# A change to a kernel

A Trainium2 kernel in Tile. Each change is traced through the code before it is run; then its result is given, and at the end why.

## The inputs

From the reference program:

~~~python
kernel_name = 'mk_conv_preact_d4_conv_nchw192_6d5073'
~~~

The reference program's inputs, by name, type and shape:

~~~text
x: float32 [2, 192, 96, 96]
L0_conv_w_reduce: float32 [180, 192]
L0_conv_b_reduce: float32 [180]
L0_conv_w_offset: float32 [360, 180]
L0_conv_b_offset: float32 [360]
L0_conv_w_dcnw: float32 [180, 180, 3, 3]
L0_conv_b_dcnw: float32 [180]
L0_conv_w_dcnh: float32 [180, 180, 3, 3]
L0_conv_b_dcnh: float32 [180]
L0_conv_w_expand: float32 [192, 180]
L0_conv_b_expand: float32 [192]
L0_conv_w_attn: float32 [2, 180]
L0_conv_b_attn: float32 [2]
L1_conv_merge_w: float32 [192, 192, 1, 1]
L1_conv_merge_b: float32 [192]
L2_conv_Wk: float32 [192, 192]
L2_conv_Wv: float32 [192, 192]
L2_conv_Wr: float32 [192, 192]
L2_conv_Wo: float32 [192, 192]
L2_conv_ln_g: float32 [192]
L2_conv_ln_b: float32 [192]
L2_conv_w_decay: float32 [192]
L2_conv_u: float32 [192]
L3_conv_W_in: float32 [768, 192]
L3_conv_conv_w: float32 [384, 1, 4]
L3_conv_conv_b: float32 [384]
L3_conv_W_x: float32 [44, 384]
L3_conv_W_dt: float32 [384, 12]
L3_conv_b_dt: float32 [384]
L3_conv_A_log: float32 [384, 16]
L3_conv_D: float32 [384]
L3_conv_W_out: float32 [192, 384]
~~~

## The kernel

This version passes the check below. Parts that the changes do not touch are left out, as marked.

~~~python
from contextlib import ExitStack
import concourse.bass as bass
from concourse import mybir
from concourse.masks import make_identity
F32 = mybir.dt.float32
I32 = mybir.dt.int32
AF = mybir.ActivationFunctionType
ALU = mybir.AluOpType
AX = mybir.AxisListType
PSUM = bass.MemoryType.PSUM
DRAM = bass.MemoryType.DRAM
B, C, H, W = 2, 192, 96, 96
HW = H * W
P = 128
CH = 96
CM, MH = 180, 90
G, CG, KK = 10, 18, 9
NS = 2 * G * KK
PITCH = 106
FRAME = 4
CW = 194
QW = 98
REACH = 3
PS = 5
WS = PS + 2 * REACH
WN = WS * WS
NPS = 20
PT = 5
LT = PT * PS * PS
SW = NPS * PS + 2
SR = PS + 2
N512 = HW // 512
KCH = -(-G * KK * CG // P)
EPS = 1e-5
DI, NST, DTR = 384, 16, 12
ND = DI // P
def rows_of(ap, n):
    return bass.AP(ap.tensor, ap.offset, [[0, n], [1, ap.size()]])
def halves(ap):
    return ap.rearrange("(k p) t -> p k t", k=2)
class Net:
    def __init__(self, tc, ctx, ins):
        self.tc, self.nc, self.ins = tc, tc.nc, ins
        nc = self.nc
        self.const = ctx.enter_context(tc.tile_pool(name="const", bufs=1))
        self.dram = ctx.enter_context(tc.tile_pool(name="dram", bufs=1, space=DRAM))
# ... lines 47 to 51 left out
    def load(self, name, shape, src=None, pool=None):
        t = (pool or self.const).tile(shape, F32, name=f"sb_{name}")
        self.nc.sync.dma_start(out=t, in_=self.ins[name] if src is None else src)
        return t
# ... lines 56 to 59 left out
    def gn(self, layer, b, stats):
# ... lines 61 to 63 left out
        with tc.tile_pool(name=f"gn{layer}{b}", bufs=1) as sm, tc.tile_pool(
            name=f"gnp{layer}{b}", bufs=1, space=PSUM
        ) as ps:
# ... lines 67 to 69 left out
            pm = ps.tile([CH, 2], F32, name="pm")
# ... lines 71 to 73 left out
            d = sm.tile([CH, 2], F32, name="d")
            nc.vector.tensor_tensor(d, mv[:, :, 0], mean, ALU.subtract)
            nc.vector.tensor_tensor(d, d, d, ALU.mult)
            nc.vector.tensor_tensor(d, d, mv[:, :, 1], ALU.add)
            pv = ps.tile([CH, 2], F32, name="pv")
            nc.tensor.matmul(pv, self.gmat, d, start=True, stop=True)
            sd = sm.tile([CH, 2], F32, name="sd")
            nc.scalar.activation(sd, pv, AF.Sqrt, bias=self.eps[:CH])
# ... lines 82 to 89 left out
    def stats_of(self, src, layer):
        nc, tc = self.nc, self.tc
        out = []
        with tc.tile_pool(name=f"st{layer}", bufs=3) as sb:
            for b in range(B):
                stats = self.new_stats(layer, b)
                for n in range(0, N512, 3):
                    xt = sb.tile([CH, 2, 3 * 512], F32, name="xt")
                    nc.sync.dma_start(
                        out=xt, in_=halves(src[b])[:, :, n * 512 : (n + 3) * 512]
# ... lines 100 to 104 left out
                            )
                out.append(stats)
        return out
    def layer0(self, x, out):
        nc, tc, ins = self.nc, self.tc, self.ins
        stats = self.stats_of(x, 0)
        new = [self.new_stats(1, b) for b in range(B)]
        with ExitStack() as ctx:
            wp = ctx.enter_context(tc.tile_pool(name="w0", bufs=1))
            xr_d, xp_d, f_d = [], [], []
            for b in range(B):
                xr_d.append(self.dram.tile([CM, HW], F32, name=f"xr_d{b}"))
                xp_d.append(self.dram.tile([PITCH, PITCH, CW], F32, name=f"xp_d{b}"))
                f_d.append(self.dram.tile([2, CM, HW], F32, name=f"f_d{b}"))
            with tc.tile_pool(name="wr0", bufs=1) as wr:
                wred = self.load_halves("w_red", CM, wr)
                bred = self.load("b_red", [MH, 2], pool=wr)
                bredbc = self.load("b_red_row", [CH, CM], rows_of(ins["b_red_row"], CH), wr)
                zero = wr.tile([PITCH, 6 * CW], F32, name="zero")
                nc.vector.memset(zero, 0.0)
                for b in range(B):
# ... lines 126 to 150 stand in the diff
    def reduce0(self, b, x, gn, wred, bred, bredbc, zero, xr_d, xp_d):
        nc, tc = self.nc, self.tc
        R = 4
        T = R * W
        F = FRAME
        end = PITCH - F - W
        with tc.tile_pool(name=f"r0{b}", bufs=3) as sb, tc.tile_pool(
            name=f"r0p{b}", bufs=2, space=PSUM
        ) as ps:
            for y in (*range(F), *range(F + H, PITCH)):
                nc.scalar.dma_start(out=xp_d[y], in_=zero[:, :CW])
            nc.scalar.dma_start(
                out=xp_d[F : F + H, :F, :].rearrange("y x c -> y (x c)"), in_=zero[:H, : F * CW]
            )
            nc.scalar.dma_start(
                out=xp_d[F : F + H, F + W :, :].rearrange("y x c -> y (x c)"),
                in_=zero[:H, : end * CW],
            )
            for r in range(0, H, R):
                xt = sb.tile([CH, 2, T], F32, name="xt")
                nc.sync.dma_start(out=xt, in_=halves(x[b])[:, :, r * W : r * W + T])
# ... lines 172 to 174 left out
                xr = sb.tile([MH, 2, T], F32, name="xr")
                for m in range(2):
                    pr = ps.tile([MH, T], F32, name="pr")
                    for k in range(2):
                        nc.tensor.matmul(
                            pr, wred[:, k, m * MH : (m + 1) * MH], xn[:, k], start=k == 0, stop=k == 1
                        )
                    nc.scalar.activation(xr[:, m], pr, AF.Identity, bias=bred[:, m : m + 1])
                nc.sync.dma_start(
                    out=xr_d.rearrange("(k p) t -> p k t", k=2)[:, :, r * W : r * W + T], in_=xr
                )
                xk = sb.tile([W, R, CW], F32, name="xk")
                nc.gpsimd.memset(xk[:, :, CM:], 0.0)
                for i in range(R):
                    pk = ps.tile([W, CM], F32, name="pk")
                    for k in range(2):
                        nc.tensor.matmul(
                            pk, xn[:, k, i * W : (i + 1) * W], wred[:, k], start=k == 0, stop=k == 1
                        )
                    nc.vector.tensor_tensor(xk[:, i, :CM], pk, bredbc, ALU.add)
                nc.scalar.dma_start(
                    out=xp_d[F + r : F + r + R, F : F + W, :].rearrange("y x c -> x y c"), in_=xk
                )
# ... lines 198 to 215 stand in the diff
                lane,
                pattern=[[0, 1]],
                base=0,
                channel_multiplier=1,
# ... lines 220 to 226 stand in the diff
                    nc.vector.tensor_scalar(ge, v, float(step * i), None, ALU.is_ge)
                    nc.vector.tensor_tensor(out, out, ge, ALU.add)
            patch = tmp.tile([P, 1], F32, name="patch")
            count(patch, lane, PS * PS, PT + 1, 0.0)
            rest = tmp.tile([P, 1], F32, name="rest")
            nc.vector.scalar_tensor_tensor(
                rest, patch, float(-PS * PS), lane, ALU.mult, ALU.add
            )
            row = tmp.tile([P, 1], F32, name="row")
            count(row, rest, PS, PS, 0.0)
            nc.vector.scalar_tensor_tensor(
                place[:, 1:2], row, float(-PS), rest, ALU.mult, ALU.add
# ... lines 239 to 245 stand in the diff
        wd = wn.tile([P, 2, KK, 2, CM], F32, name="wd")
        wl = wn.tile([P, KK, CM], F32, name="wl")
        nc.gpsimd.memset(wd, 0.0)
        nc.gpsimd.memset(wl, 0.0)
        for cv in range(2):
            src = ins["w_dcn"][cv].rearrange("(g t c) o -> g c t o", g=G, t=KK)
            for g in range(G):
                at = g % 4 * 32
                if g < 8:
                    dst = wd[at : at + CG, cv, :, g // 4, :]
                else:
                    at += cv * 64
# ... lines 258 to 280 stand in the diff
                nc.gpsimd.memset(xs[:, :, :, 2 + W :], 0.0)
                if r0:
                    nc.gpsimd.memset(xs[:, :, :r0, 2 : 2 + W], 0.0)
                if r0 + n < SR:
                    nc.gpsimd.memset(xs[:, :, r0 + n :, 2 : 2 + W], 0.0)
                for k in range(2):
                    nc.sync.dma_start(
                        out=xs[:, k, r0 : r0 + n, 2 : 2 + W],
                        in_=xr_d[k * MH : (k + 1) * MH, lo * W : hi * W].rearrange(
                            "p (y x) -> p y x", x=W
                        ),
                    )
                return xs
            def shifted(ap, t, c0, n):
                ky, kx = t // 3, t % 3
                return ap[..., 2 - ky : 2 - ky + PS, c0 + 2 - kx : c0 + 2 - kx + n * PS].rearrange(
                    "p i (a j) -> p a i j", j=PS
                )
            def offsets(xs):
                ot = s1.tile([P, 5, NPS * PS * PS], F32, name="ot")
                for h in range(5):
                    n = min(2, KK - 2 * h)
                    pt = pst.tile([P, NPS * PS * PS], F32, name="pt")
                    for k in range(2):
# ... lines 305 to 311 stand in the diff
                                tile_position=(0, e * 64),
# ... lines 313 to 331 stand in the diff
                        if e < 2
                        else po[:LT, lo : lo + 40].unsqueeze(1),
# ... lines 334 to 378 stand in the diff
                    for q in range(m):
                        nc.tensor.transpose(
                            pt[:WN, q], sp[:LT, q0 + q], self.ident[:LT, :LT]
# ... lines 382 to 509 stand in the diff
            wp = ctx.enter_context(tc.tile_pool(name=f"w0f{b}", bufs=1))
            sb = ctx.enter_context(tc.tile_pool(name=f"d0{b}", bufs=1))
            pso = ctx.enter_context(tc.tile_pool(name=f"d0o{b}", bufs=1, space=PSUM))
            pst = ctx.enter_context(tc.tile_pool(name=f"d0t{b}", bufs=2, space=PSUM))
            psf = ctx.enter_context(tc.tile_pool(name=f"d0f{b}", bufs=2, space=PSUM))
            quad_d = self.dram.tile([QW * QW * G, 4 * CG], F32, name=f"quad_d{b}")
            woff = self.load(
                "w_off", [MH, 2, 2 * NS], ins["w_off"].rearrange("(k p) o -> p k o", k=2), wp
            )
            base = self.load("b_off", [P, 2 * NS], rows_of(ins["b_off"], P), wp)
            taps = self.load("c_taps", [P, 2 * NS], rows_of(ins["c_taps"], P), wp)
            nc.vector.tensor_tensor(base, base, taps, ALU.add)
            groups = self.load("c_groups", [P, NS], rows_of(ins["c_groups"], P), wp)
            wd = wp.tile([P, 2, KCH, CM], F32, name="wd")
            full = (KCH - 1) * P
            for cv in range(2):
                src = ins["w_dcn"][cv]
                nc.sync.dma_start(
                    out=wd[:, cv, : KCH - 1, :],
                    in_=src[:full].rearrange("(i p) o -> p i o", p=P),
                )
# ... lines 531 to 536 stand in the diff
                q = sb.tile([QW, 4, G, CG], F32, name="q")
                for i in range(2):
                    nc.sync.dma_start(
                        out=q[:, 2 * i : 2 * i + 2].rearrange("x j g c -> x j (g c)"),
                        in_=bass.AP(
                            xp_d.tensor,
                            xp_d.offset + ((i + corner) * PITCH + corner) * CW + y * (PITCH * CW),
                            [[CW, QW], [CW, 2], [1, CM]],
                        ),
                    )
                t = sb.tile([QW, G, 4, CG], F32, name="t")
                nc.vector.tensor_copy(t, q.rearrange("x k g c -> x g k c"))
                nc.sync.dma_start(
                    out=quad_d[bass.ds(y * (QW * G), QW * G)].rearrange("(x g) c -> x (g c)", g=G),
                    in_=t.rearrange("x g k c -> x (g k c)"),
                )
            with tc.For_i(0, HW // P, 1) as ti:
                xr = sb.tile([MH, 2, P], F32, name="xr")
                nc.sync.dma_start(
                    out=xr,
                    in_=xr_d.rearrange("(k p) t -> p k t", k=2)[:, :, bass.ds(ti * P, P)],
                )
                place = sb.tile([P, 2, 1], F32, name="place")
                nc.sync.dma_start(out=place, in_=ins["c_place"][:, :, bass.ds(ti, 1)])
                po = pso.tile([P, 2, NS], F32, name="po")
                pof = po.rearrange("p a s -> p (a s)")
                for k in range(2):
                    nc.tensor.matmul(pof, xr[:, k], woff[:, k], start=k == 0, stop=k == 1)
                pos = sb.tile([P, 2 * NS], F32, name="pos")
                for a in range(2):
                    nc.vector.scalar_tensor_tensor(
                        pos[:, a * NS : (a + 1) * NS],
                        po[:, a],
                        place[:, a],
                        base[:, a * NS : (a + 1) * NS],
# ... lines 572 to 574 left out
                nc.vector.tensor_scalar(pos, pos, 0.0, float(W + 1), ALU.max, ALU.min)
                whole = sb.tile([P, 2 * NS], I32, name="whole")
                nc.vector.tensor_copy(whole, pos)
                lo = sb.tile([P, 2, NS], F32, name="lo")
                lof = lo.rearrange("p a s -> p (a s)")
                nc.vector.tensor_copy(lof, whole)
                over = sb.tile([P, 2 * NS], F32, name="over")
                nc.vector.tensor_tensor(over, lof, pos, ALU.is_gt)
                nc.vector.tensor_tensor(lof, lof, over, ALU.subtract)
                d = sb.tile([P, 2, 2, NS], F32, name="d")
                nc.vector.tensor_tensor(
                    d[:, :, 1], pos.rearrange("p (a s) -> p a s", a=2), lo, ALU.subtract
                )
                nc.vector.tensor_scalar(d[:, :, 0], d[:, :, 1], -1.0, 1.0, ALU.mult, ALU.add)
                wt = sb.tile([P, 2, 2, NS], F32, name="wt")
# ... lines 590 to 600 left out
                idx = sb.tile([P, NS], I32, name="idx")
                nc.vector.scalar_tensor_tensor(idx, row, float(G), groups, ALU.mult, ALU.add)
                for cv in range(2):
                    g = sb.tile([P, S, 4 * CG], F32, name="g")
# ... lines 605 to 613 left out
                    w4 = wt.rearrange("p i j s -> p s (i j)")[:, cv * S : (cv + 1) * S]
                    nc.vector.tensor_tensor(
                        g4, g4, w4.unsqueeze(3).to_broadcast([P, S, 4, CG]), ALU.mult
# ... lines 617 to 620 left out
                    val = sb.tile([P, S, CG], F32, name="val")
                    nc.vector.tensor_tensor(val, g4[:, :, 0], g4[:, :, 1], ALU.add)
                    vf = val.rearrange("p s c -> p (s c)")
                    vT = sb.tile([P, KCH, P], F32, name="vT")
                    size = [min(P, S * CG - i * P) for i in range(KCH)]
                    for i0 in range(0, KCH, 4):
                        pt = pst.tile([P, 4, P], F32, name="pt")
                        n = min(4, KCH - i0)
                        for i in range(n):
                            c = size[i0 + i]
                            nc.tensor.transpose(
                                pt[:c, i, :], vf[:, (i0 + i) * P : (i0 + i) * P + c], self.ident
                            )
                        c = size[i0]
                        nc.scalar.copy(vT[:c, i0 : i0 + n, :], pt[:c, :n, :])
                    pf = psf.tile([MH, 2, P], F32, name="pf")
                    for m in range(2):
                        for i in range(KCH):
                            nc.tensor.matmul(
                                pf[:, m],
                                wd[: size[i], cv, i, m * MH : (m + 1) * MH],
                                vT[: size[i], i, :],
                                start=i == 0,
                                stop=i == KCH - 1,
                            )
                    f = sb.tile([MH, 2, P], F32, name="f")
                    for m in range(2):
                        nc.scalar.activation(
                            f[:, m], pf[:, m], AF.Identity, bias=bd[:, cv, m : m + 1]
                        )
# ... lines 651 to 662 stand in the diff
        with tc.tile_pool(name=f"e0{b}", bufs=3) as sb, tc.tile_pool(
            name=f"e0s{b}", bufs=1
        ) as sm, tc.tile_pool(name=f"e0p{b}", bufs=4, space=PSUM) as ps, tc.tile_pool(
# ... lines 666 to 674 stand in the diff
            )
            pl = pa.tile([CH, 2], F32, name="pl")
            for k in range(2):
                nc.tensor.matmul(pl, avg96[:, k], wat[:, k], start=k == 0, stop=k == 1)
            lg = sm.tile([CH, 2], F32, name="lg")
            nc.vector.tensor_tensor(lg, pl, bat, ALU.add)
            top = sm.tile([CH, 1], F32, name="top")
            nc.vector.tensor_tensor(top, lg[:, 0:1], lg[:, 1:2], ALU.max)
            nc.vector.tensor_scalar(lg, lg, top, None, ALU.subtract)
            nc.scalar.activation(lg, lg, AF.Exp)
            nc.vector.tensor_tensor(top, lg[:, 0:1], lg[:, 1:2], ALU.add)
            nc.vector.reciprocal(top, top)
            at = sm.tile([CH, 2], F32, name="at")
            nc.vector.tensor_scalar(at, lg, top, None, ALU.mult)
            for n in range(HW // T):
                cols = slice(n * T, (n + 1) * T)
                ft = sb.tile([MH, 2, 2, T], F32, name="ft")
                for cv in range(2):
                    nc.sync.dma_start(
                        out=ft[:, cv],
                        in_=f_d[cv].rearrange("(k p) t -> p k t", k=2)[:, :, cols],
                    )
                xt = sb.tile([CH, 2, T], F32, name="xt")
                nc.sync.dma_start(out=xt, in_=halves(x[b])[:, :, cols])
                mix = sb.tile([MH, 2, T], F32, name="mix")
                nc.scalar.activation(mix, ft[:, 1], AF.Copy, scale=at[:MH, 0:1])
                nc.vector.scalar_tensor_tensor(
                    mix, ft[:, 0], at[:MH, 1:2], mix, ALU.mult, ALU.add
                )
                y = sb.tile([CH, 2, T], F32, name="y")
                for m in range(2):
# ... lines 706 to 714 left out
                    nc.vector.scalar_tensor_tensor(
                        y[:, m], pe, bex[:, m : m + 1], xt[:, m], ALU.add, ALU.add
                    )
                    nc.vector.bn_stats(new[:, m, n, :], y[:, m])
                nc.scalar.dma_start(out=halves(out[b])[:, :, cols], in_=y)
    def layer1(self, x, out, stats):
        nc, tc = self.nc, self.tc
        R = 16
        T = R * W
        new = [self.new_stats(2, b) for b in range(B)]
        gns = [self.gn(1, b, stats[b]) for b in range(B)]
        with tc.tile_pool(name="w1", bufs=1) as wp, tc.tile_pool(
            name="l1", bufs=2
        ) as sb, tc.tile_pool(name="l1p", bufs=4, space=PSUM) as ps:
            wm = self.load_halves("w_merge", C, wp)
            bm = self.load("b_merge", [CH, 2], pool=wp)
            for b in range(B):
                for r in range(0, H, R):
                    lo, hi = max(r - 1, 0), min(r + R + 1, H)
# ... lines 734 to 767 left out
                    for i in range(T // 512):
                        cols = slice(i * 512, (i + 1) * 512)
# ... lines 770 to 794 left out
    def layer2(self, x, out, stats):
# ... lines 796 to 800 left out
        with ExitStack() as ctx:
            wp = ctx.enter_context(tc.tile_pool(name="w2", bufs=1))
            sb = ctx.enter_context(tc.tile_pool(name="l2", bufs=2))
            s1 = ctx.enter_context(tc.tile_pool(name="l2s", bufs=1))
            ps = ctx.enter_context(tc.tile_pool(name="l2p", bufs=4, space=PSUM))
            pn = ctx.enter_context(tc.tile_pool(name="l2n", bufs=1, space=PSUM))
            po = ctx.enter_context(tc.tile_pool(name="l2o", bufs=2, space=PSUM))
# ... lines 808 to 814 left out
            ones = wp.tile([CH, CH], F32, name="ones")
# ... lines 816 to 829 left out
            def wkv(m, xn, back, last):
# ... lines 831 to 857 left out
                b2 = sb.tile([CH, T], F32, name="b2")
# ... lines 859 to 883 left out
            def load(b, c):
                xt = sb.tile([CH, 2, T], F32, name="xt")
                nc.sync.dma_start(out=xt, in_=halves(x[b])[:, :, c * T : (c + 1) * T])
                xn = sb.tile([CH, 2, T], F32, name="xn")
                for k in range(2):
                    self.normalize(xn[:, k], xt[:, k], gns[b], k)
                return xt, xn
            def forward(b):
                last = [None, None]
# ... lines 893 to 899 left out
            def backward(b):
                last = [None, None]
                for c in reversed(range(NC)):
# ... lines 903 to 923 left out
                    for i in range(T // 512):
                        cols = slice(i * 512, (i + 1) * 512)
                        pm = pn.tile([CH, 512], F32, name="pm")
# ... lines 927 to 934 left out
                        pv = pn.tile([CH, 512], F32, name="pv")
# ... lines 936 to 971 left out
    def layer3(self, x, out, stats):
        nc, tc, ins = self.nc, self.tc, self.ins
        T = 768
        NH = 2
        TN = T // NH
        NC = HW // T
        gns = [self.gn(3, b, stats[b]) for b in range(B)]
        with ExitStack() as ctx:
            wp = ctx.enter_context(tc.tile_pool(name="w3", bufs=1))
            sb = ctx.enter_context(tc.tile_pool(name="l3", bufs=2))
            s1 = ctx.enter_context(tc.tile_pool(name="l3s", bufs=1))
            sc = ctx.enter_context(tc.tile_pool(name="l3c", bufs=3))
            dr = ctx.enter_context(tc.tile_pool(name="l3d", bufs=2, space=DRAM))
            ps = ctx.enter_context(tc.tile_pool(name="l3p", bufs=2, space=PSUM))
# ... lines 986 to 993 left out
            b2 = self.load("b_dt", [P, ND], pool=wp)
# ... lines 995 to 1002 left out
            def prepare(b, c):
# ... lines 1004 to 1008 left out
                us = sb.tile([P, ND, T], F32, name="us")
# ... lines 1010 to 1012 left out
                for d in range(ND):
                    xi = s1.tile([P, T + 3], F32, name="xi")
                    nc.scalar.copy(xi[:, 0:3], tail[:, d])
                    for j in range(2 * NH):
                        z, i = divmod(j, NH)
                        cols = slice(i * TN, (i + 1) * TN)
                        pe = ps.tile([P, TN], F32, name="pe")
                        at = z * DI + d * P
# ... lines 1021 to 1037 left out
                for i in range(NH):
                    cols = slice(i * TN, (i + 1) * TN)
# ... lines 1040 to 1053 left out
                for d in range(ND):
                    e = s1.tile([P, T], F32, name="e")
                    for i in range(NH):
                        cols = slice(i * TN, (i + 1) * TN)
# ... lines 1058 to 1073 left out
            def scan(c, n, got, acc):
                _, us, _, bc, dl, du = got
# ... lines 1076 to 1098 left out
            def finish(b, c, got, acc):
                xt, us, zs = got[:3]
                y = s1.tile([P, ND, T], F32, name="y")
                for d in range(ND):
                    for i in range(NH):
                        cols = slice(i * TN, (i + 1) * TN)
# ... lines 1105 to 1113 left out
                for i in range(NH):
                    cols = slice(i * TN, (i + 1) * TN)
# ... lines 1116 to 1130 left out
            got = prepare(*steps[0])
            for s, (b, c) in enumerate(steps):
# ... lines 1133 to 1139 left out
                got = then
def network(tc, ins, out):
    with ExitStack() as ctx:
        net = Net(tc, ctx, ins)
        x = ins["x"]
        xs = [net.dram.tile([B, C, HW], F32, name=f"x{i}_d") for i in range(1, 4)]
# ... lines 1146 to 1155 left out
    off = (2, G, KK, 2)
    place = np.arange(HW).reshape(-1, P).T
    tap = np.arange(2 * G * KK) % KK
    got = {
        "x": a["x"].reshape(B, C, HW),
        "w_red": l0["w_reduce"].T,
        "b_red": col(l0["b_reduce"], MH),
        "b_red_row": l0["b_reduce"],
        "w_off": l0["w_offset"].reshape(*off, CM).transpose(4, 3, 0, 1, 2).reshape(CM, 2 * NS),
# ... lines 1165 to 1208 left out
    ins = {
        k[3:]: nc.dram_tensor(k, v.shape, mybir.dt.from_np(v.dtype), kind="ExternalInput").ap()
        for k, v in arrays.items()
    }
# ... lines 1213 to 1217 left out
~~~

## The check

Each version is built for the chip and then run in the instruction-level simulator with its race detector on. The run must end, and the outputs must be finite and agree with the reference within bounds. A version can fail by a data race, a semaphore race, a deadlock, NaN or inf, wrong values, a read of memory that it has not written, or a refusal by the build. The simulator fills memory that was never written with NaN and refuses most reads of bytes that still belong to an earlier tile. Tile gives a tile its slot at its first write; tiles of one tag take their slots in the order in which the code first writes them, while other ready work may be reordered; a deadlock over slots is found when the kernel is built.

## Change 1, to the kernel above

~~~diff
--- before.py
+++ after.py
@@ -126,25 +126,25 @@
                     self.reduce0(
                         b, x, self.gn(0, b, stats[b]), wred, bred, bredbc, zero, xr_d[b], xp_d[b]
                     )
-            bd = self.load("b_dcn", [MH, 2, 2], pool=wp)
             far = wp.tile([1, B], I32, name="far")
-            sums = [wp.tile([MH, 2, 2, NPS], F32, name=f"sums{b}") for b in range(B)]
+            sums = [self.dram.tile([2, CM], F32, name=f"sums_d{b}") for b in range(B)]
             with tc.tile_pool(name="wn0", bufs=1) as wn:
                 con = self.near_constants(wn)
                 for b in range(B):
-                    self.near0(b, xr_d[b], xp_d[b], f_d[b], sums[b], far, con, bd)
+                    self.near0(b, xr_d[b], xp_d[b], f_d[b], sums[b], far, con)
             for b in range(B):
                 rv = nc.values_load(far[0:1, b : b + 1], min_val=0, max_val=1)
                 with tc.If(rv > 0):
-                    self.far0(b, xr_d[b], xp_d[b], f_d[b], sums[b], bd)
+                    self.far0(b, xr_d[b], xp_d[b], f_d[b], sums[b])
+            we = ctx.enter_context(tc.tile_pool(name="we0", bufs=1))
             wex = self.load(
-                "w_exp", [MH, 2, C], ins["w_exp"].rearrange("(k p) o -> p k o", k=2), wp
+                "w_exp", [MH, 2, C], ins["w_exp"].rearrange("(k p) o -> p k o", k=2), we
             )
-            bex = self.load("b_exp", [CH, 2], pool=wp)
+            bex = self.load("b_exp", [CH, 2], pool=we)
             wat = self.load(
-                "w_attn", [MH, 2, 2], ins["w_attn"].rearrange("(k p) o -> p k o", k=2), wp
+                "w_attn", [MH, 2, 2], ins["w_attn"].rearrange("(k p) o -> p k o", k=2), we
             )
-            bat = self.load("b_attn", [CH, 2], rows_of(ins["b_attn"], CH), wp)
+            bat = self.load("b_attn", [CH, 2], rows_of(ins["b_attn"], CH), we)
             for b in range(B):
                 self.expand0(b, x, out, f_d[b], sums[b], wex, bex, wat, bat, new[b])
         return new
@@ -198,18 +198,24 @@
     def near_constants(self, wn):
         nc, tc, ins = self.nc, self.tc, self.ins
         con = {}
-        woff = wn.tile([MH, 2, KK, 64], F32, name="woff")
+        woff = wn.tile([MH, 2, KK * 4 * G + 24], F32, name="woff")
         nc.vector.memset(woff, 0.0)
         with tc.tile_pool(name="wo0", bufs=1) as tmp:
             raw = self.load(
                 "w_off", [MH, 2, 2 * NS], ins["w_off"].rearrange("(k p) o -> p k o", k=2), tmp
             )
             for k in range(2):
-                nc.vector.tensor_copy(
-                    woff[:, k, :, : 4 * G], raw[:, k].rearrange("p (s t) -> p t s", t=KK)
-                )
+                for a in range(2):
+                    for cv in range(2):
+                        nc.vector.tensor_copy(
+                            woff[:, k, : KK * 4 * G].rearrange(
+                                "p (t a g c) -> p a c t g", t=KK, a=2, c=2
+                            )[:, a, cv],
+                            raw[:, k].rearrange("p (a c g t) -> p a c t g", a=2, c=2, t=KK)[
+                                :, a, cv
+                            ],
+                        )
         con["woff"] = woff
-        con["base"] = self.load("b_off", [P, 2 * NS], rows_of(ins["b_off"], P), wn)
         with tc.tile_pool(name="pl0", bufs=1) as tmp:
             lane = tmp.tile([P, 1], F32, name="lane")
             nc.gpsimd.iota(
@@ -220,7 +226,7 @@
                 allow_small_or_imprecise_dtypes=True,
             )
             ge = tmp.tile([P, 1], F32, name="ge")
-            place = wn.tile([P, 2], F32, name="place")
+            place = tmp.tile([P, 2], F32, name="place")
             def count(out, v, step, n, start):
                 nc.vector.memset(out, start)
                 for i in range(1, n):
@@ -239,7 +245,22 @@
             )
             nc.vector.tensor_scalar(place[:, 1:2], place[:, 1:2], float(REACH), None, ALU.add)
             nc.vector.tensor_scalar(place[:, 0:1], row, float(REACH), None, ALU.add)
-        con["place"] = place
+            raw = self.load("b_off", [P, 2 * NS], rows_of(ins["b_off"], P), tmp)
+            base = wn.tile([P, 2, NS], F32, name="base")
+            for a in range(2):
+                for cv in range(2):
+                    nc.vector.tensor_scalar(
+                        base[:, a].rearrange("p (g c t) -> p g c t", c=2, t=KK)[:, :, cv],
+                        raw.rearrange("p (a c g t) -> p a c g t", a=2, c=2, t=KK)[:, a, cv],
+                        place[:, a : a + 1],
+                        None,
+                        ALU.add,
+                    )
+        con["base"] = base.rearrange("p a s -> p (a s)")
+        step = wn.tile([P, WS], F32, name="step")
+        for w in range(WS):
+            nc.vector.memset(step[:, w : w + 1], float(w))
+        con["step"] = step
         ones = wn.tile([P, 1], F32, name="ones")
         nc.vector.memset(ones, 1.0)
         con["ones"] = ones
@@ -258,23 +279,34 @@
                     dst = wl[at : at + CG]
                 nc.sync.dma_start(out=dst, in_=src[g])
         con["wd"], con["wl"] = wd, wl
+        b1 = wn.tile([P, 2], F32, name="b1")
+        b2 = wn.tile([P, 1], F32, name="b2")
+        rest = CM - P
+        for cv in range(2):
+            src = ins["b_dcn"][:, cv]
+            nc.sync.dma_start(out=b1[:MH, cv : cv + 1], in_=src[:, 0:1])
+            nc.sync.dma_start(out=b1[MH:, cv : cv + 1], in_=src[: P - MH, 1:2])
+            nc.sync.dma_start(out=b2[cv * 64 : cv * 64 + rest], in_=src[P - MH :, 1:2])
+        con["b1"], con["b2"] = b1, b2
         return con
-    def near0(self, b, xr_d, xp_d, f_d, sums, far, con, bd):
+    def near0(self, b, xr_d, xp_d, f_d, sums, far, con):
         nc, tc = self.nc, self.tc
         with ExitStack() as ctx:
             sb = ctx.enter_context(tc.tile_pool(name=f"n0{b}", bufs=2))
             s1 = ctx.enter_context(tc.tile_pool(name=f"n0s{b}", bufs=1))
-            s3 = ctx.enter_context(tc.tile_pool(name=f"n0t{b}", bufs=3))
-            sv = ctx.enter_context(tc.tile_pool(name=f"n0v{b}", bufs=6))
-            pso = ctx.enter_context(tc.tile_pool(name=f"n0o{b}", bufs=1, space=PSUM))
+            ss = ctx.enter_context(tc.tile_pool(name=f"n0t{b}", bufs=5))
             pst = ctx.enter_context(tc.tile_pool(name=f"n0q{b}", bufs=3, space=PSUM))
+            s3 = ctx.enter_context(tc.tile_pool(name=f"n0u{b}", bufs=3))
             psv = ctx.enter_context(tc.tile_pool(name=f"n0w{b}", bufs=2, space=PSUM))
             psf = ctx.enter_context(tc.tile_pool(name=f"n0f{b}", bufs=1, space=PSUM))
-            most = s1.tile([P, 2 * NS], F32, name="most")
+            rest = CM - P
+            tot1 = s1.tile([P, 2, NPS], F32, name="tot1")
+            tot2 = s1.tile([P, NPS], F32, name="tot2")
+            most = s1.tile([P, 2, 4 * 2 * KK], F32, name="most")
             nc.vector.memset(most, 0.0)
             edge = FRAME - 1 - REACH
             def strip(i):
-                xs = sb.tile([MH, 2, SR, SW], F32, name="xs")
+                xs = s1.tile([MH, 2, SR, SW], F32, name="xs")
                 lo, hi = max(PS * i - 2, 0), min(PS * i + PS, H)
                 r0, n = lo - (PS * i - 2), hi - lo
                 nc.gpsimd.memset(xs[:, :, :, 0:2], 0.0)
@@ -305,7 +337,7 @@
                         for e in range(n):
                             nc.tensor.matmul(
                                 pt[e * 64 : e * 64 + 64],
-                                con["woff"][:, k, 2 * h + e],
+                                con["woff"][:, k, (2 * h + e) * 4 * G : (2 * h + e) * 4 * G + 64],
                                 shifted(xs[:, k], 2 * h + e, 0, NPS),
                                 start=k == 0,
                                 stop=k == 1,
@@ -313,19 +345,19 @@
                             )
                     nc.scalar.copy(ot[: n * 64, h], pt[: n * 64])
                 return ot
-            def hats(ot, j):
-                po = pso.tile([P, 512], F32, name="po")
+            def positions(ot, j):
+                po = pst.tile([P, 512], F32, name="pt")
                 for h in range(5):
                     n = 104 if h < 4 else 40
                     nc.tensor.transpose(
                         po[:LT, h * 104 : h * 104 + n], ot[:n, h, j * LT : (j + 1) * LT], self.ident[:n, :n]
                     )
-                off = sb.tile([P, 2 * NS], F32, name="off")
+                u = s3.tile([P, 2, NS], F32, name="u")
                 for e in range(3):
                     tap = slice(e, 8, 2) if e < 2 else slice(8, 9)
                     lo, n = (e * 64, 4) if e < 2 else (416, 1)
                     nc.vector.tensor_tensor(
-                        off[:LT].rearrange("p (s t) -> p t s", t=KK)[:, tap],
+                        u[:LT].rearrange("p a (s t) -> p t (a s)", t=KK)[:, tap],
                         po[:LT, : n * 104].rearrange("p (h w) -> p h w", w=104)[
                             :, :, lo : lo + 40
                         ]
@@ -334,45 +366,46 @@
                         con["base"][:LT].rearrange("p (s t) -> p t s", t=KK)[:, tap],
                         ALU.add,
                     )
-                u = sb.tile([P, 2 * NS], F32, name="u")
+                return u
+            def hats(u, g0, ng):
+                n = ng * 2 * KK
+                h = sb.tile([P, 2, 4 * 2 * KK, WS], F32, name="h")
+                hs = h[:LT, :, :n]
+                at = slice(g0 * 2 * KK, g0 * 2 * KK + n)
                 for a in range(2):
-                    nc.vector.tensor_scalar(
-                        u[:LT, a * NS : (a + 1) * NS],
-                        off[:LT, a * NS : (a + 1) * NS],
-                        con["place"][:LT, a : a + 1],
-                        None,
-                        ALU.add,
-                    )
-                h = s1.tile([P, WS, 2, NS], F32, name="h")
-                hf = h.rearrange("p w a s -> p w (a s)")
-                for w in range(WS):
-                    nc.vector.tensor_scalar(hf[:LT, w], u[:LT], float(w), None, ALU.subtract)
-                nc.scalar.activation(hf[:LT], hf[:LT], AF.Abs)
-                nc.vector.tensor_tensor(most[:LT], most[:LT], hf[:LT, WS // 2], ALU.max)
-                nc.scalar.activation(
-                    hf[:LT], hf[:LT], AF.Relu, bias=con["ones"][:LT], scale=-1.0
-                )
+                    nc.vector.tensor_tensor(
+                        hs[:, a],
+                        u[:LT, a, at].unsqueeze(2).to_broadcast([LT, n, WS]),
+                        con["step"][:LT].unsqueeze(1).to_broadcast([LT, n, WS]),
+                        ALU.subtract,
+                    )
+                    nc.scalar.activation(hs[:, a], hs[:, a], AF.Abs)
+                nc.vector.tensor_tensor(
+                    most[:LT, :, :n], most[:LT, :, :n], hs[..., WS // 2], ALU.max
+                )
+                for a in range(2):
+                    nc.scalar.activation(
+                        hs[:, a], hs[:, a], AF.Relu, bias=con["ones"][:LT], scale=-1.0
+                    )
                 return h
             def windows(i, j):
-                xw = sb.tile([P, PT, CW], F32, name="xw")
-                for a in range(PT):
+                xw = sb.tile([P, 2 * PT, CW], F32, name="xw")
+                for a in range(2 * PT):
                     y, x = PS * i + edge, PS * (j * PT + a) + edge
-                    nc.sync.dma_start(
-                        out=xw[:WN, a],
-                        in_=xp_d[y : y + WS, x : x + WS],
-                    )
+                    nc.sync.dma_start(out=xw[:WN, a], in_=xp_d[y : y + WS, x : x + WS])
                 return xw
-            def weigh(h, s0, n):
-                sp = s3.tile([P, 18, WN], F32, name="sp")
-                hy = h[:LT, :, 0, s0 : s0 + n].rearrange("p w s -> p s w")
-                hx = h[:LT, :, 1, s0 : s0 + n].rearrange("p w s -> p s w")
+            def weigh(h, g):
+                n = 2 * KK
+                sp = sb.tile([P, n, WN], F32, name="sp")
+                hy = h[:LT, 0, g * n : (g + 1) * n]
+                hx = h[:LT, 1, g * n : (g + 1) * n]
                 nc.vector.tensor_tensor(
-                    sp[:LT, :n].rearrange("p s (y x) -> p s y x", x=WS),
+                    sp[:LT].rearrange("p s (y x) -> p s y x", x=WS),
                     hy.unsqueeze(3).to_broadcast([LT, n, WS, WS]),
                     hx.unsqueeze(2).to_broadcast([LT, n, WS, WS]),
                     ALU.mult,
                 )
-                st = s3.tile([P, 18, LT], F32, name="st")
+                st = ss.tile([P, n, LT], F32, name="st")
                 for q0 in range(0, n, 4):
                     m = min(4, n - q0)
                     pt = pst.tile([P, 4, LT], F32, name="pt")
@@ -382,128 +415,122 @@
                         )
                     nc.scalar.copy(st[:WN, q0 : q0 + m], pt[:WN, :m])
                 return st
-            def sample(xw, sts, gs):
-                val = sv.tile([P, KK, PT, PS * PS], F32, name="val")
-                for a0 in range(0, PT, 2):
-                    m = min(2, PT - a0)
-                    pv = psv.tile([P, 2, 256], F32, name="pv")
-                    for a in range(m):
+            def sample(val, u, xw, j, g0):
+                ng = min(4, G - g0)
+                h = hats(u, g0, ng)
+                sts = [weigh(h, g) for g in range(ng)]
+                a = 0
+                while a < PT:
+                    m = 1 if len(sts) == 4 else min(2, PT - a)
+                    n = 2 * KK if len(sts) == 4 else KK
+                    w = n * PS * PS
+                    pv = psv.tile([P, 512], F32, name="pv")
+                    for e in range(m):
                         for q in range(4):
-                            st, at = sts[q]
+                            st = sts[q % len(sts)]
+                            g = g0 + q % len(sts)
+                            s0 = 0 if len(sts) == 4 else q // 2 * KK
+                            at = (a + e) * PS * PS
                             nc.tensor.matmul(
-                                pv[q * 32 : q * 32 + 32, a, : KK * PS * PS],
-                                xw[:WN, a0 + a, gs[q] * CG : gs[q] * CG + 32],
-                                st[
-                                    :WN,
-                                    at : at + KK,
-                                    (a0 + a) * PS * PS : (a0 + a + 1) * PS * PS,
-                                ],
+                                pv[q * 32 : q * 32 + 32, e * w : (e + 1) * w],
+                                xw[:WN, j * PT + a + e, g * CG : g * CG + 32],
+                                st[:WN, s0 : s0 + n, at : at + PS * PS],
                                 start=True,
                                 stop=True,
                                 tile_position=(0, q * 32),
                             )
+                    c0 = (j * PT + a) * PS * PS
                     nc.vector.tensor_copy(
-                        val[:, :, a0 : a0 + m].rearrange("p t a l -> p a t l"),
-                        pv[:, :m, : KK * PS * PS].rearrange("p a (t l) -> p a t l", t=KK),
-                    )
-                return val
-            def convolve(vals, last, fa, j):
-                pfs = []
-                for cv in range(2):
-                    pfs.append(psf.tile([P, 2, SR, PT * PS + 2], F32, name=f"pf{cv}"))
-                for cv in range(2):
-                    for m in range(2):
-                        for i in range(2):
-                            for t in range(KK):
-                                nc.tensor.matmul(
-                                    shifted(pfs[cv][:MH, m], t, 0, PT),
-                                    con["wd"][:, cv, t, i, m * MH : (m + 1) * MH],
-                                    vals[cv][i][:, t].rearrange("p a l -> p (a l)"),
-                                    start=m == 0 and i == 0 and t == 0,
-                                    stop=False,
-                                    skip_group_check=True,
-                                )
+                        val[:, :n, c0 : c0 + m * PS * PS].rearrange(
+                            "p s (e l) -> p e s l", e=m
+                        ),
+                        pv[:, : m * w].rearrange("p (e s l) -> p e s l", e=m, s=n),
+                    )
+                    a += m
+            def convolve(pfs, i, val):
+                first = i == 0
                 for m in range(2):
+                    cols = slice(0, P) if m == 0 else slice(P, CM)
                     for t in range(KK):
                         for cv in range(2):
-                            at = slice(cv * 64, cv * 64 + 64)
+                            to = pfs[cv] if m == 0 else pfs[2][cv * 64 : cv * 64 + rest]
+                            at = slice(cv * 64, cv * 64 + 64) if i == 2 else slice(0, P)
+                            wt = con["wl"][at, t] if i == 2 else con["wd"][:, cv, t, i]
                             nc.tensor.matmul(
-                                shifted(pfs[cv][:MH, m], t, 0, PT),
-                                con["wl"][at, t, m * MH : (m + 1) * MH],
-                                last[at, t].rearrange("p a l -> p (a l)"),
-                                start=False,
-                                stop=t == KK - 1,
+                                shifted(to, t, 0, 2 * PT),
+                                wt[:, cols],
+                                val[at, t if i == 2 else cv * KK + t],
+                                start=first and t == 0,
+                                stop=i == 2 and t == KK - 1,
                                 skip_group_check=True,
-                                tile_position=(cv * 64, 0),
+                                tile_position=(at.start, m * cv * 64),
                             )
-                c0 = j * PT * PS
-                for cv in range(2):
-                    to = fa[:, cv, :, :, c0 : c0 + PT * PS + 2]
-                    nc.vector.tensor_tensor(to, to, pfs[cv][:MH], ALU.add)
             def done(i, fa):
                 lo, hi = max(PS * i - 2, 0), min(PS * i + 3, H)
                 r0, n = lo - (PS * i - 2), hi - lo
-                f = s1.tile([MH, 2, 2, PS * W], F32, name="f")
-                for cv in range(2):
-                    for m in range(2):
-                        nc.scalar.activation(
-                            f[:, cv, m, : n * W].rearrange("p (y x) -> p y x", x=W),
-                            fa[:, cv, m, r0 : r0 + n, 2 : 2 + W],
-                            AF.Identity,
-                            bias=bd[:, cv, m : m + 1],
-                        )
-                nc.vector.tensor_reduce(
-                    sums[:, :, :, i].rearrange("p m c -> p c m"), f[:, :, :, : n * W], AX.X, ALU.add
-                )
+                f = s1.tile([P, 3, PS * W], F32, name="f")
+                for c in range(3):
+                    nc.scalar.activation(
+                        f[:, c, : n * W].rearrange("p (y x) -> p y x", x=W),
+                        fa[:, c, r0 : r0 + n, 2 : 2 + W],
+                        AF.Identity,
+                        bias=con["b1"][:, c : c + 1] if c < 2 else con["b2"],
+                    )
+                nc.vector.tensor_reduce(tot1[:, :, i], f[:, :2, : n * W], AX.X, ALU.add)
+                nc.vector.tensor_reduce(tot2[:, i : i + 1], f[:, 2, : n * W], AX.X, ALU.add)
                 for cv in range(2):
                     nc.scalar.dma_start(
-                        out=f_d[cv].rearrange("(k p) t -> p k t", k=2)[:, :, lo * W : hi * W],
-                        in_=f[:, cv, :, : n * W],
-                    )
-            fb = None
+                        out=f_d[cv, :P, lo * W : hi * W], in_=f[:, cv, : n * W]
+                    )
+                    nc.scalar.dma_start(
+                        out=f_d[cv, P:, lo * W : hi * W],
+                        in_=f[cv * 64 : cv * 64 + rest, 2, : n * W],
+                    )
+            fa = s1.tile([P, 3, SR, SW], F32, name="fa")
+            keep = SR - PS
+            nc.gpsimd.memset(fa, 0.0)
             for i in range(NPS):
                 ot = offsets(strip(i))
-                fa = sb.tile([MH, 2, 2, SR, SW], F32, name="fa")
-                keep = SR - PS
-                if fb is None:
-                    nc.gpsimd.memset(fa, 0.0)
-                else:
-                    nc.gpsimd.memset(fa[:, :, :, keep:], 0.0)
+                if i:
+                    nc.gpsimd.tensor_copy(fa[:, :, :keep], fa[:, :, PS:])
+                    nc.gpsimd.memset(fa[:, :, keep:], 0.0)
+                for j in range(0, NPS // PT, 2):
+                    xw = windows(i, j)
+                    us = [positions(ot, j + e) for e in range(2)]
+                    wide = 2 * PT * PS + 2
+                    pfs = [psf.tile([P, SR, wide], F32, name=f"pf{c}") for c in range(3)]
+                    for l in range(3):
+                        val = sb.tile([P, 2 * KK, 2 * LT], F32, name="val")
+                        for e in range(2):
+                            sample(val, us[e], xw, e, 4 * l)
+                        convolve(pfs, l, val)
+                    c0 = j * PT * PS
+                    for c in range(2):
+                        to = fa[:, c, :, c0 : c0 + wide]
+                        nc.vector.tensor_tensor(to, to, pfs[c], ALU.add)
                     for cv in range(2):
-                        nc.gpsimd.tensor_copy(fa[:, cv, :, :keep], fb[:, cv, :, PS:])
-                fb = fa
-                for j in range(NPS // PT):
-                    xw = windows(i, j)
-                    h = hats(ot, j)
-                    sts = {}
-                    for cv in range(2):
-                        for g in range(0, G, 2):
-                            sts[cv, g] = None
-                    def lots(keys):
-                        got = []
-                        for cv, g in keys:
-                            st = weigh(h, cv * G * KK + g * KK, 2 * KK)
-                            got += [(st, 0), (st, KK)]
-                        return got
-                    vals = []
-                    for cv in range(2):
-                        vals.append(
-                            [
-                                sample(xw, lots([(cv, g), (cv, g + 2)]), list(range(g, g + 4)))
-                                for g in (0, 4)
-                            ]
-                        )
-                    last = sample(xw, lots([(0, 8), (1, 8)]), [8, 9, 8, 9])
-                    convolve(vals, last, fa, j)
+                        at = slice(cv * 64, cv * 64 + rest)
+                        to = fa[at, 2, :, c0 : c0 + wide]
+                        nc.vector.tensor_tensor(to, to, pfs[2][at], ALU.add)
                 done(i, fa)
+            for c in range(2):
+                t1 = s1.tile([P, 1], F32, name="t1")
+                nc.vector.tensor_reduce(t1, tot1[:, c], AX.X, ALU.add)
+                nc.sync.dma_start(out=sums[c, :P].unsqueeze(1), in_=t1)
+            t2 = s1.tile([P, 1], F32, name="t2")
+            nc.vector.tensor_reduce(t2, tot2, AX.X, ALU.add)
+            for cv in range(2):
+                nc.sync.dma_start(
+                    out=sums[cv, P:].unsqueeze(1), in_=t2[cv * 64 : cv * 64 + rest]
+                )
             m1 = s1.tile([P, 1], F32, name="m1")
-            nc.vector.tensor_reduce(m1, most, AX.X, ALU.max)
-            pm = pso.tile([1, P], F32, name="po")
+            nc.vector.tensor_reduce(m1, most.rearrange("p a s -> p (a s)"), AX.X, ALU.max)
+            pm = pst.tile([1, P], F32, name="pt")
             nc.tensor.transpose(pm, m1, self.ident)
             m2 = s1.tile([1, 1], F32, name="m2")
             nc.vector.tensor_reduce(m2, pm, AX.X, ALU.max)
             nc.vector.tensor_scalar(far[:, b : b + 1], m2, float(WS // 2), None, ALU.is_gt)
-    def far0(self, b, xr_d, xp_d, f_d, sums, bd):
+    def far0(self, b, xr_d, xp_d, f_d, sums_d):
         nc, tc, ins = self.nc, self.tc, self.ins
         S = G * KK
         with ExitStack() as ctx:
@@ -531,6 +558,8 @@
                 nc.sync.dma_start(
                     out=wd[: G * KK * CG - full, cv, KCH - 1, :], in_=src[full:]
                 )
+            bd = self.load("b_dcn", [MH, 2, 2], pool=wp)
+            sums = wp.tile([MH, 2, 2], F32, name="sums")
             nc.vector.memset(sums, 0.0)
             corner = FRAME - 1
             with tc.For_i(0, QW, 1) as y:
@@ -651,12 +680,16 @@
                     part = sb.tile([MH, 2, 1], F32, name="part")
                     nc.vector.tensor_reduce(part, f, AX.X, ALU.add)
                     nc.vector.tensor_tensor(
-                        sums[:, :, cv, 0:1], sums[:, :, cv, 0:1], part, ALU.add
+                        sums[:, :, cv : cv + 1], sums[:, :, cv : cv + 1], part, ALU.add
                     )
                     nc.sync.dma_start(
                         out=f_d[cv].rearrange("(k p) t -> p k t", k=2)[:, :, bass.ds(ti * P, P)],
                         in_=f,
                     )
+            for cv in range(2):
+                nc.sync.dma_start(
+                    out=sums_d[cv].rearrange("(k p) -> p k", k=2), in_=sums[:, :, cv]
+                )
     def expand0(self, b, x, out, f_d, sums, wex, bex, wat, bat, new):
         nc, tc = self.nc, self.tc
         T = 512
@@ -666,9 +699,12 @@
             name=f"e0q{b}", bufs=1, space=PSUM
         ) as pa:
             avg = sm.tile([MH, 2], F32, name="avg")
-            nc.vector.tensor_reduce(
-                avg, sums.rearrange("p m c t -> p m (c t)"), AX.X, ALU.add
-            )
+            total = sm.tile([MH, 2, 2], F32, name="total")
+            for cv in range(2):
+                nc.sync.dma_start(
+                    out=total[:, :, cv], in_=sums[cv].rearrange("(k p) -> p k", k=2)
+                )
+            nc.vector.tensor_reduce(avg, total, AX.X, ALU.add)
             avg96 = sm.tile([MH, 2, CH], F32, name="avg96")
             nc.vector.tensor_scalar(
                 avg96, avg.unsqueeze(2).to_broadcast([MH, 2, CH]), 1.0 / HW, None, ALU.mult
~~~

### Trace

1. The diff in order.
 - `layer0`: `bd` goes; `sums` becomes DRAM `[2, CM]`; expand weights move to pool `we0`.
 - `near_constants`: `woff` is packed `(t a g c)` with 24 spare columns; `base` absorbs `place`, layout `(a, g c t)`; new `step`, `b1`, `b2`.
 - `near0` pools: PSUM tags are `pt` (3), `pv` (2), `pf0..2` (1 each); SBUF `xs`, `fa` single; `st` has 5 slots, `u` has 3.
 - `positions`, `hats`, `windows`, `weigh`, `sample`, `convolve`, `done` are rewritten for two patch lots at once, with output channels split 128 + 52.
 - `far0` and `expand0`: sums travel through DRAM.

2. PSUM space. `pt` is at most `[P, 512]` F32, 2048 bytes, one bank: 3. `pv` `[P, 512]`: 2. `pf` `[P, 7, 52]` is 364 words, 1456 bytes: 3. The total is 8 banks, which fits exactly.

3. SBUF space. `sb`: h 6336, xw 7760, sp 8712, val 18000, twice, 81616. `ss`: 5 × 9000 = 45000. `u`: 3 × 1440 = 4320. `s1`: xs 5712, ot 10000, f 5760, fa 8568, most 576 and small ones, about 30900. `wn`: about 37000, mostly wd 25920 and wl 6480. That is about 198.8 KB against about 212,800 bytes usable. The constants pool must fit in about 14 KB. Its body is partly left out; the exact total cannot be formed.

4. Is the overlapping `woff` slice in range? Tap 8 reads `320 : 384`, and the width is 360 + 24 = 384. Columns 40..63 of a tap hold the next tap's weights, or zero at the end, so `ot` rows 40..63 are finite. `positions` takes only `lo : lo + 40` with lo 0, 64 or 416. Both `woff` and `base` use (a, g, c) around the tap, and `u` is `(a s)` with stride 9 inside 180, so the slots agree.

5. Does `base` keep its value after `tmp` closes? It is a `wn` tile; `place` and `raw` are read only inside the block. The sum is the same offset plus place as before, apart from rounding.

6. `hats`: g0 = 0, 4 give ng = 4, n = 72; g0 = 8 gives n = 36. `u[:LT, a, at]` takes 72..143 in the middle and 144..179 at the end, within 180. `step` is written in all 11 columns. `most` covers `:n` and is zeroed first. These close.

7. `sample`, g0 = 0: w = 18 × 25 = 450, one patch per `pv`. g0 = 8: w = 225, m = 2, 2, 1, at most 450 columns. All four q write 32 partitions, so the 128-partition copy reads written PSUM. The largest channel slice is 9 × 18 + 32 = 194 = CW. In the last lot q = 0..3 are (g8,c0), (g9,c0), (g8,c1), (g9,c1), matching the `wl` rows `g % 4 * 32 + cv * 64`.

8. Windows: the last x is 5 × 19 = 95, plus 11 makes 106 = PITCH. In range.

9. `convolve`, bits. For `pf0`/`pf1`, the first matmul at i = 0, t = 0 clears the bank; later taps add or overwrite, and nine shifts cover all 7 × 52. For `pf2`, cv 0 writes partitions 0..51 (quadrants 0, 1) and cv 1 writes 64..115 (quadrants 2, 3). The Trainium skill's "PSUM — Partial Sum Buffer" page has the clear act per bank and quadrant, so the second start leaves the first group alone. The reads take `pfs[2][at]`, 52 partitions each, all written.

10. Do tile positions collide? At i = 2, m = 1 the tiles are (0, 0) and (64, 64), different row tiles into one bank. The vendor's guide quoted on that page forbids simultaneous access by different row tiles, while the measured collision is per bank × quadrant, and these quadrants are disjoint. This stays a possible B, not certain.

11. Slots. Four `st` live against 5 slots, two `u` against 3, `pf` released by the adds into `fa` before the next j writes it. `pt` is released by its copy or by the `u` adds. No request waits for its own later use. Single `xs` and `ot` only serialise strips.

12. `fa` carry: rows 0..1 take rows 5..6, with no overlap, and then rows 2..6 are zeroed. All 128 partitions of all three blocks were zeroed at the start, so `fa[:, 2]` rows 52..63 and 116..127 are zero.

13. Who writes the biases? `b1[:MH]` and `b1[MH:]` cover 0..89 and 90..127, complete for both cv. For `b2`, the only writer is `nc.sync.dma_start(out=b2[cv * 64 : cv * 64 + rest], ...)` with rest = 52: partitions 0..51 and 64..115. No memset precedes it, and `b2 = wn.tile([P, 1], F32, name="b2")` gives no contents.

14. Who reads `b2`? `done` at strip 0, c = 2: `nc.scalar.activation(f[:, c, ...], fa[:, c, ...], AF.Identity, bias=... else con["b2"])`. The output, input and bias all span 128 partitions. The bias is a per-partition pointer operand, as the skill's "ScalarE: Activation LUTs" page describes, so lanes 52..63 and 116..127 load the unwritten bytes of `b2`. Nothing narrows the access.

15. Could those bytes be harmless? The address lies in a region that earlier pools used; whatever remains is another tile's data, or the NaN fill. The results go to `f[:, 2]` in those lanes, then `tot2` and `t2`. The DMAs out take only 52 partitions at 0 and 64, so the outputs would be right. The read itself is still of unwritten memory, on every schedule, at i = 0.

16. Remaining places. The `sums` DRAM tile: `near0` writes `:P` and `P:`, 128 + 52 = 180. `far0` overwrites with the `(k p)` view, and `expand0` reads the same view and reduces over cv. `far0` loads its own `bd` and clears its `sums`. No fault here.

17. Weighing. The row-tile pair in `pf2` is only possible. The unwritten lanes of `b2`, read by the activation in `done(0, fa)`, are certain. The likely report is an uninitialised or stale read.

Verdict before the run: it reads memory that it has not written, or goes out of bounds (chance of passing: 7 in 100).

### Result

The version read memory that it had not written, or went out of bounds.

~~~text
RuntimeError: Attempt to read data for sbuf tensor b2_2026 (id: 249) accessed memory that's potentially conflicting with
  - xk_1833 (line 186, 
~~~

## Trying a fix

Steps 13 and 14 found it. The refused tensor b2_2026 is the bias column `b2`, and xk_1833, line 186, is an earlier tile whose bytes its unwritten lanes 52..63 and 116..127 still hold. The message is cut after that line number. A full write of `b2` before its DMAs is needed.

~~~diff
--- before.py
+++ after.py
@@ -282,4 +282,5 @@
         b1 = wn.tile([P, 2], F32, name="b1")
         b2 = wn.tile([P, 1], F32, name="b2")
+        nc.vector.memset(b2, 0.0)
         rest = CM - P
         for cv in range(2):
~~~

The memset writes all 128 lanes of `b2`, and the two DMAs then overwrite 0..51 and 64..115, ordered after it by the overlap. No space is added. What remains is what the first fault may hide: the `pf2` row-tile pair, the 32-row `pv` writes, and the values of the new layouts. The refused read comes in the first strip's `done`, after one full round of sampling and convolving, so building and space are already proved. Chance of passing: 77 in 100.

The patched version passed the check.

The run confirms that the memset removes the undefined read and that the new layouts give values within bounds; the patched version was not run on a chip. The two `b2` DMAs now wait for the memset, and nothing of the change is given up. The forecast's "one full round" is short: `range(0, NPS // PT, 2)` gives j = 0 and 2, two rounds before `done`. No other printed place shows the same slip. The try names `xk` for both gaps, but `xk` is a `[W, R, CW]` tile of 96 partitions: it can have left its data only in lanes 52..63, and the cut message does not show what lanes 116..127 hold.

## Why change 1 failed

The rule that decides the case comes from the check: most reads of bytes that still belong to an earlier tile are refused, whether or not the result is used.

Before the change the bias was `bd`, a `[MH, 2, 2]` tile loaded whole, and `done` ran on those same 90 lanes.

By the code, a chip's outputs would not change: the DMAs out leave the 24 gap lanes behind. Only the checker objects, so the memset quiets the check and changes no output.

The trace in hindsight. The verdict was right. Steps 13 and 14 decided it: the list of the lanes written to `b2` (52 + 52 of 128) set against the full-width bias operand. Step 15 foresaw both another tile's leftover data and correct outputs; the message shows the first, and the second was not run.

Step 3 rested partly on left-out lines for the constants; since the failing version was built and simulated, its space doubt is settled. Step 10 raised the row tiles (0, 0) and (64, 64) in the bank of `pf2`. The patched version keeps those lines, so the simulator does not object, but that settles nothing about the chip.

To carry over. When a change packs remainder rows into a 128-partition tile at offsets such as 0 and 64, list the partitions that the writes to each such tile cover and compare them with every full-width operand, bias included. Gap lanes whose results are discarded are still read.
